# A change to a kernel

A Trainium2 kernel in raw Bass. Each change is traced through the code before it is run; then its result is given, and at the end why.

## The inputs

From the reference program:

~~~python
kernel_name = 'mk_hybrid_d1_jaxref_r8_90fca9'
~~~

The reference program's inputs, by name, type and shape:

~~~text
L0_attn_a_x: float32 [4, 1024, 128]
L0_attn_a_omega_proj_w: float32 [2016, 128]
L0_attn_a_omega_proj_b: float32 [2016]
L0_attn_a_omega_out_w: float32 [128, 64]
L0_attn_a_omega_out_b: float32 [128]
L0_attn_a_vq_proj_in_w: float32 [64, 128]
L0_attn_a_vq_proj_in_b: float32 [64]
L0_attn_a_vq_proj_out_w: float32 [128, 64]
L0_attn_a_vq_proj_out_b: float32 [128]
L0_attn_a_codebook: float32 [32, 64]
L0_attn_a_omega_mix: float32 []
L0_attn_a_vq_mix: float32 []
L0_attn_a_norm_w: float32 [128]
L0_attn_b_Wq: float32 [16, 8, 128]
L0_attn_b_bq: float32 [16, 8]
L0_attn_b_Wk: float32 [16, 8, 128]
L0_attn_b_bk: float32 [16, 8]
L0_attn_b_Wv: float32 [16, 8, 128]
L0_attn_b_bv: float32 [16, 8]
L0_attn_b_Wo: float32 [128, 128]
L0_attn_b_bo: float32 [128]
L0_ffn_router_w: float32 [8, 128]
L0_ffn_w1: float32 [8, 128, 256]
L0_ffn_w2: float32 [8, 256, 128]
~~~

## The kernel

This version passes the check below. Parts that the changes do not touch are left out, as marked.

~~~python
from contextlib import ExitStack
import concourse.bass as bass
from concourse import mybir
ALU = mybir.AluOpType
ACT = mybir.ActivationFunctionType
AX = mybir.AxisListType
F32 = mybir.dt.float32
F32R = mybir.dt.float32r
I32 = mybir.dt.int32
U32 = mybir.dt.uint32
P = 128
B, L, D = 4, 1024, 128
TPB = L // P
# ... lines 14 to 19 stand in the diff
CH = HID // P
H, DH = 16, 8
HG = 4
NG = H // HG
RB = 32
STEPS = 2 * TPB
BSTEPS = NG * STEPS
LN_EPS, RMS_EPS, NORM_EPS = 1e-5, 1e-6, 1e-12
RSQRT_MAGIC = 1597463007.0
OMEGA_HALF = OD * OD // 2
C_ID, C_NMQ, C_NMK, C_IOTA, C_ONE, C_END = 0, 128, 129, 130, 162, 163
def ds(start, n):
    return bass.ds(start, n)
# ... lines 33 to 46 left out
def hybrid_layer(nc, a, out):
    ctx = ExitStack()
    with ctx:
        def sb(name, shape, dt=F32):
            return ctx.enter_context(nc.sbuf_tensor(name, shape, dt))
        def ps(name, shape, dt=F32):
            return ctx.enter_context(nc.psum_tensor(name, shape, dt))
        def sem(name):
            return ctx.enter_context(nc.semaphore(name))
        x = sb("x", [P, B * TPB * D])
        hTh = sb("hTh", [P, 4 * BLK], F32R)
        hTl = sb("hTl", [P, 4 * BLK], F32R)
        w1h = sb("w1h", [P, E * HID], F32R)
        w1l = sb("w1l", [P, E * HID], F32R)
        w2s = sb("w2s", [P, E * CH, D])
        Km = sb("Km", [P, NG, HG, L], F32R)
        Q = sb("Q", [P, NG, L], F32R)
        PB = sb("PB", [P, 2, HG, BLK])
        SC = sb("SC", [P, 4096])
        VH = sb("VH", [P, 2048])
        Vg = sb("Vg", [P, 2, TPB, HG, RB])
        Kst = sb("Kst", [P, BLK], F32R)
        tr = sb("tr", [P, BLK], F32R)
# ... lines 70 to 74 left out
        woT = sb("woT", [P, D])
# ... lines 76 to 80 left out
        nwb = sb("nwb", [P, D])
        cbb = sb("cbb", [P, D])
        small = sb("small", [P, 64])
        ones = sb("ones", [1, P])
        wexp = sb("wexp", [P, TPK * E])
        hb = sb("hb", [P, TPK, D])
        ident = cst[:, C_ID:C_ID + P]
# ... lines 88 to 91 left out
        hTa = PB[:].rearrange("p a j n -> p (a j n)")
        w_om = SC[:]
        ob = SC[:, 0:1024].rearrange("p (t c) -> p t c", c=P)
        oT2 = SC[:, 1024:2048]
        MX = SC[:, 2048:2560].rearrange("p (t c) -> p t c", c=P)
        accS = SC[:, 2560:3072]
# ... lines 98 to 115 stand in the diff
        lg = sb("lg", [P, TPK, E])
        m8 = sb("m8", [P, TPK, 8])
        ix = sb("ix", [P, TPK, 8], U32)
        ixf = sb("ixf", [P, TPK, 2])
        dd = sb("dd", [P, TPK])
# ... lines 121 to 128 left out
        Ub = vgf[0:OD, 1024:1280].rearrange("p (b j) -> p b j", b=B)
        Nn = SC[0:OD, 2560:2816].rearrange("p (b j) -> p b j", b=B)
        Wout = vgf[0:OD, 1280:1408]
        Wouth = vgf[0:OD, 1408:1536]
        Mg = SC[:, 1536:2048].rearrange("p (b d) -> p b d", b=B)
        wpi = vgf[:, 1536:1600]
        wpo = vgf[0:VD, 1600:1728]
        code = vgf[0:VC, 1728:1792]
        coden = vgf[0:VC, 1792:1856]
        bpb = vgf[0:B, 1856:1920]
        crow = SC[0:1, 2048:2560].rearrange("p (b d) -> p b d", b=B)
        row = lgT[0:1, :].rearrange("p (k d) -> p k d", k=4)
        cbrow = vgf[0:1, 1920:2048]
# ... lines 142 to 148 left out
        ssn = sb("ssn", [VC, 2])
# ... lines 150 to 158 left out
        bvc = sb("bvc", [P, 1])
        mix = small[:, 0:1]
        vqm = small[:, 1:2]
        six = ps("six", [P, 6, BLK])
        big, s1 = six[:, 0:4], six[:, 4:6]
        se = six[:, 0:2]
        sm = six[:, 2:6].rearrange("p (r a) n -> p r (a n)", a=2)
        acc = ps("acc", [P, BLK])
# ... lines 167 to 173 stand in the diff
            "cn_ready", "cnt_done", "cnt_taken", "vsc_done", "oh_ready", "oht_done", "oht_taken", "code_done",
            "vq_ready", "crow_done", "crow_ready", "mg_ready", "cb_ready", "cbr_done", "cbr_taken", "cbb_done",
            "cbb_ready", "a2_done", "a2_sq", "t_ready", "x1_ready",
            "router_done", "lgt_stored", "lg_done", "lg_taken", "d_ready", "ed_ready",
            "hid_done", "relu_done", "sqv_done", "sqa_done", "y_done", "comb_done",
            "s2_done", "s1_done", "pv_done", "exp_done", "max_done", "acc_stored",
            "qkp_done", "qkp_taken", "qk_split", "km_stored", "mx_ready", "mxt_done", "q_shifted",
            "ot_done", "o_normed", "obt_done", "obt_stored", "wo_done", "x_added", "x_biased",
            "v_done", "v_stored", "vg_ready", "out_stored", "mx_zeroed")}
        G_ = S.__getitem__
        x_loaded = [G_(f"x{b}_loaded") for b in range(B)]
# ... lines 185 to 190 stand in the diff
            for b in range(B):
                sp.dma_start(x[:, b * L:(b + 1) * L], xv[:, b, :]).then_inc(x_loaded[b], 16)
                if b == 0:
                    sp.dma_start(cst[:], a["cst"]).then_inc(G_("cst_loaded"), 16)
            sp.dma_start(w1f.rearrange("p (e h) -> p e h", e=E),
                         a["w1"].rearrange("e d h -> d e h")).then_inc(G_("w1_loaded"), 16)
            sp.dma_start(w_om, a["w_om"]).then_inc(G_("wom_loaded"), 16)
            for dst, src in ((Wout, a["woutT"]), (wpi, a["wpiT"]), (wpo, a["wpoT"]), (code, a["cb"]),
                             (row[0:1, 0, :], a["bpo"]), (row[0:1, 1, :], a["bout"]), (row[0:1, 2, :], a["bo"]),
                             (bpc[:], a["bpi"].rearrange("a n -> n a")), (bpb, a["bpi"].broadcast_to([B, VD])),
                             (mix, a["mix"].broadcast_to([P, 1])), (vqm, a["vqm"].broadcast_to([P, 1])),
                             (nwb[:], a["nw"].broadcast_to([P, D])), (bvc[:], a["bv"].rearrange("a n -> n a"))):
                sp.dma_start(dst, src).then_inc(G_("vq_loaded"), 16)
            for dst, src in ((wqf[:, 0:NG * P], a["wqs"]), (wqf[:, NG * P:2 * NG * P], a["wks"]),
                             (rwf[:], a["rwT"])):
                sp.dma_start(dst, src).then_inc(G_("wqk_loaded"), 16)
# ... lines 207 to 225 stand in the diff
                    for j in range(HG):
                        sp.dma_start(Km[RB * j:RB * (j + 1), g, j, half * BLK:(half + 1) * BLK].bitcast(F32),
                                     Kst[RB * j:RB * (j + 1), :].bitcast(F32)).then_inc(G_("km_stored"), 16)
            sp.wait_ge(G_("km_zeroed"), 1)
            spread_keys(0, 0)
            spread_keys(1, 1)
            with sp.Fori(0, B - 1) as b:
# ... lines 233 to 237 left out
            with sp.Fori(0, B) as b:
                for u in range(2):
                    sp.wait_ge(G_("comb_done"), E * (NBLK + 2 * b + u + 1))
                    sp.dma_start(ov[:, ds(b, 1), u, :], x[:, ds(b * L + u * BLK, BLK)]
                                 .rearrange("p (o n) -> p o n", o=1)).then_inc(G_("out_stored"), 16)
            sp.wait_ge(G_("out_stored"), 16 * NBLK)
        @block.gpsimd
        def _(pl):
            pl.memset(ones[0:1, :], 1.0).then_inc(G_("fills_done"), 1)
# ... lines 247 to 250 left out
            pl.tensor_tensor(w1l[:], w1f, w1h[:].bitcast(F32), ALU.subtract).then_inc(G_("w1_split"), 1)
            pl.wait_ge(G_("wqk_loaded"), 48)
            pl.tensor_copy(rwh[:], rwf[:]).then_inc(G_("rw_split"), 1)
            pl.wait_ge(G_("rw_split"), 1)
            pl.tensor_tensor(rwl[:], rwf[:], rwh[:].bitcast(F32), ALU.subtract).then_inc(G_("rw_split"), 1)
# ... lines 256 to 258 left out
            def residual_add(n):
                pl.wait_ge(G_("t_ready"), n + 1)
                pl.tensor_tensor(x[:, n * BLK:(n + 1) * BLK], x[:, n * BLK:(n + 1) * BLK], tA[:, n % 2, :],
                                 ALU.add).then_inc(G_("x1_ready"), 1)
            for n in range(NBLK):
                residual_add(n)
            def low_part(kind, n):
                m = NBLK * (kind - 1) + n + 1
                pl.wait_ge(G_("ht_ready"), ln_count(kind, n))
                pl.tensor_tensor(hTl[:, ds((n % 4) * BLK, BLK)], hf_block(n), hTh[:, ds((n % 4) * BLK, BLK)]
                                 .bitcast(F32), ALU.subtract).then_inc(G_("hlo_ready"), 1)
                return m
            def hf_block(n):
                return VH[:, ds(1024 + (n % 2) * BLK, BLK)]
# ... lines 273 to 275 left out
            for s, (hi, lo) in enumerate(((wqh, wql), (wkh, wkl))):
                pl.tensor_copy(hi[:], wq4[:, s]).then_inc(G_("wqk_split"), 1)
                pl.wait_ge(G_("wqk_split"), 2 * s + 1)
                pl.tensor_tensor(lo[:], wq4[:, s], hi[:].bitcast(F32), ALU.subtract).then_inc(G_("wqk_split"), 1)
# ... lines 280 to 284 left out
            with pl.Fori(2, NBLK) as n:
                low_part(1, n)
            def bias_block(n):
                pl.wait_ge(G_("h_ready"), ln_count(2, n))
                xb = x[:, ds(n * BLK, BLK)].rearrange("p (t c) -> p t c", c=D)
                pl.tensor_tensor(xb, xb, cbb[:].rearrange("p (o c) -> p o c", o=1).broadcast_to([P, TPK, D]),
                                 ALU.add).then_inc(G_("x_biased"), 1)
            def group_values(g):
                v = Vst.rearrange("p (t h d) -> p t h d", t=TPB, d=DH)[:, :, HG * g:HG * (g + 1), :]
                pl.tensor_tensor(Vg[:, g % 2, :, :, 0:DH], v, one.broadcast_to([P, TPB, HG, DH]), ALU.mult).then_inc(G_("vg_ready"), 1)
# ... lines 295 to 299 left out
            pl.wait_ge(G_("cbb_ready"), 1)
# ... lines 301 to 319 left out
            attention_batch(B - 1, True)
            low_part(3, 0)
            with pl.Fori(1, NBLK) as n:
                low_part(3, n)
        @block.scalar
# ... lines 325 to 331 stand in the diff
                if n:
                    act.wait_ge(G_("a2_sq"), n)
                for i in range(TPK):
                    ins = act.activation(sqA[:, i * D:(i + 1) * D], big[:, n % 4, i * P:(i + 1) * P], ACT.Square,
                                         accum_out=ssq[:, n * TPK + i:n * TPK + i + 1])
                ins.then_inc(G_("a2_sq"), 1)
            def ht_out(kind, n, guard=None):
                act.wait_ge(G_("lnt_done"), ln_count(kind, n))
                if guard is not None:
                    act.wait_ge(*guard)
                act.activation(VH[:, ds(1024 + (n % 2) * BLK, BLK)], misc[:], ACT.Copy)
                act.activation(hTh[:, ds((n % 4) * BLK, BLK)], misc[:], ACT.Copy).then_inc(G_("ht_ready"), 1)
            def lo_free(kind, n):
                return G_("hlo_ready"), NBLK * (kind - 1) + n - 1
            def experts_block(f, n, last, beside=None):
                N = NBLK * f + n
                act.wait_ge(G_("router_done"), N + 1)
                act.activation(lgT[:], s1[0:E, 0, :], ACT.Copy).then_inc(G_("lgt_stored"), 1)
                for e in range(E):
                    for c in range(CH):
                        q = CH * e + c
                        act.wait_ge(G_("hid_done"), CH * E * N + q + 1)
                        if c == 0 and not (f == 0 and n_is(n, 0) and e < 2):
                            act.wait_ge(G_("sqv_done"), E * N + e - 1)
                        act.activation(relu_b[:, q % 4, :], big[:, q % 2, :], ACT.Relu
                                       ).then_inc(G_("relu_done"), 1)
                    act.wait_ge(G_("relu_done"), CH * E * N + CH * e + 2)
                    if not (f == 0 and n_is(n, 0) and e < 2):
                        act.wait_ge(G_("y_done"), E * N + e - 1)
                    act.activation(sq_b[:, 2 * (e % 2) + 1, :], relu_b[:, (CH * e + 1) % 4, :], ACT.Square
# ... lines 362 to 369 left out
            def n_is(n, v):
                return isinstance(n, int) and n == v
            def experts(f):
                kind = 2 * f + 1
                if f == 0:
                    act.wait_ge(G_("par_done"), 8)
                    act.wait_ge(G_("ub_loaded"), 32 * B)
                    ht_out(kind, 0)
                experts_block(f, 0, False, attention_end if f else None)
                with act.Fori(1, NBLK - 1) as n:
                    experts_block(f, n, False)
                experts_block(f, NBLK - 1, True, None if f else attention_start)
            def attention_start(e):
                if e == 0:
                    act.wait_ge(G_("attw_loaded"), 64)
                    act.activation(bqs, bqk[:, 0:NG], ACT.Copy, scale=DH ** -0.5).then_inc(G_("cb_ready"), 1)
# ... lines 386 to 393 left out
            def proj_out(count, task, g):
                act.wait_ge(G_("qkp_done"), count + task + 1)
                if not (isinstance(count, int) and count + task < 1):
# ... lines 397 to 399 left out
                act.activation(qf[:, task % 2, :], misc[:], ACT.Identity, bias=bias, scale=scale)
                act.activation(tr[:], misc[:], ACT.Identity, bias=bias, scale=scale
                               ).then_inc(G_("qkp_taken"), 1)
            def v_out(count, r):
                act.wait_ge(G_("v_done"), count + r + 1)
                act.activation(Vst[:, r * BLK:(r + 1) * BLK], misc[:], ACT.Copy).then_inc(G_("v_stored"), 1)
# ... lines 406 to 412 left out
            def output_rows(b, r):
                act.wait_ge(G_("obt_done"), 2 * b + r + 1)
                act.activation(oT2[:, r * BLK:(r + 1) * BLK], misc[:], ACT.Copy).then_inc(G_("obt_stored"), 1)
            def attention_batch(b, first, last):
                for k in range(BSTEPS):
                    g, kk = divmod(k, STEPS)
                    for j in range(HG):
                        act.wait_ge(G_("s2_done"), HG * (BSTEPS * b + k) + j + 1)
                        if j == 0 and not (first and k < 2):
                            act.wait_ge(G_("pv_done"), BSTEPS * b + k - 1)
                        act.activation(PB[:, k % 2, j, :], se[:, j % 2, :], ACT.Exp).then_inc(G_("exp_done"), 1)
                    if kk in (0, 8) and k > 0:
                        acc_out(b, k // 8 - 1, first)
                    if k == 0 and not first:
                        acc_out(b - 1, 7)
                    if k in (3, 8) and not first:
# ... lines 429 to 435 left out
                    if not last and g in (0, 1) and kk == 14:
                        ht_out(2, 2 * b + 2 + g, (G_("hlo_ready"), NBLK + 2 * b + 1 + g))
                    if last and g == 3 and kk == 9:
                        ht_out(3, 0, (G_("v_done"), 2 * B))
            def acc_out(b, i, first=False):
                act.wait_ge(G_("pv_done"), BSTEPS * b + 8 * (i + 1))
                if not (first and i == 0):
                    act.wait_ge(G_("ot_done"), 8 * b + i)
                act.activation(accS, acc[:], ACT.Copy).then_inc(G_("acc_stored"), 1)
# ... lines 445 to 451 left out
        def _(dve):
            link = Chain(dve, G_("dve_step"))
            def rsqrt(v, y, t):
                yi = y.bitcast(I32)
                link(dve.tensor_scalar(yi, v.bitcast(I32), 1, None, ALU.arith_shift_right))
                link(dve.tensor_scalar(yi, yi, -1.0, RSQRT_MAGIC, ALU.mult, ALU.add))
                for _ in range(3):
# ... lines 459 to 504 stand in the diff
            link(dve.tensor_tensor(v4n[:], v4[:], v4[:], ALU.mult))
            link(dve.reduce_sum(ssn[0:B, 1:2], v4n[:], AX.X))
            rsqrt(ssn[:], rsn[:], ntn[:])
# ... lines 508 to 536 stand in the diff
            for s in range(3):
                dve.wait_ge(G_("om_done"), s + 1)
                z = acc[0:OD, :].rearrange("p (b d) -> p b d", b=B)
                y = Mg[0:OD]
                if s == 0:
                    dve.scalar_tensor_tensor(out=y, in0=z, scalar=1.0 / 6.0, in1=over_b(Wouth.rearrange(
                        "p (o d) -> p o d", o=1)), op0=ALU.mult, op1=ALU.add).then_inc(G_("om_taken"), 1)
                elif s == 1:
                    dve.tensor_tensor(y, z, over_b(Wout.rearrange("p (o d) -> p o d", o=1)), ALU.add
# ... lines 546 to 573 stand in the diff
                if not (f == 0 and n_is(n, 0) and e == 0):
                    dve.wait_ge(G_("comb_done"), E * N + e)
                for i in range(TPK):
                    xt = x[:, ds(n * BLK + i * D, D)]
                    ins = dve.scalar_tensor_tensor(out=xt, in0=big[:, 2 + e % 2, i * D:(i + 1) * D],
                                                   scalar=wexp[:, i * E + e:i * E + e + 1], in1=xt,
                                                   op0=ALU.mult, op1=ALU.add)
                ins.then_inc(G_("comb_done"), 1)
            def top_two(N):
                dve.wait_ge(G_("lg_done"), N + 1)
                dve.tensor_copy(lg[:], s1[:, 1, 0:TPK * E].rearrange("p (t e) -> p t e", e=E)
# ... lines 585 to 590 left out
                dve.tensor_tensor(dd[:], m8[:, :, 1], m8[:, :, 0], ALU.subtract).then_inc(G_("d_ready"), 1)
# ... lines 592 to 595 left out
            def expert_weights(N):
                dve.wait_ge(G_("ed_ready"), N + 1)
                link(dve.tensor_scalar(eds[:], ed[:], 1.0, None, ALU.add))
                link(dve.reciprocal(pr[:, 0, :], eds[:]))
                link(dve.tensor_tensor(pr[:, 1, :], ed[:], pr[:, 0, :], ALU.mult))
                io = iota[:, 0:E].rearrange("p (o e) -> p o e", o=1).broadcast_to([P, TPK, E])
                for s, w in enumerate((wa, wb)):
                    ins = dve.tensor_tensor(w[:], io, ixf[:, :, s:s + 1].broadcast_to([P, TPK, E]), ALU.is_equal)
                link(ins)
                for s, w in enumerate((wa, wb)):
                    ins = dve.tensor_tensor(w[:], w[:], pr[:, s, :].rearrange("p (t o) -> p t o", o=1)
                                            .broadcast_to([P, TPK, E]), ALU.mult)
                link(ins)
                link(dve.tensor_tensor(wexp[:], wa[:].rearrange("p t e -> p (t e)"),
                                       wb[:].rearrange("p t e -> p (t e)"), ALU.add))
            def experts_block(f, n, last, beside=None):
                N = NBLK * f + n
                for e in range(E):
                    dve.wait_ge(G_("relu_done"), CH * E * N + CH * e + 1)
                    if not (f == 0 and n_is(n, 0) and e < 2):
                        dve.wait_ge(G_("y_done"), E * N + e - 1)
                    rl = relu_b[:, (CH * e) % 4, :]
                    dve.tensor_tensor(sq_b[:, 2 * (e % 2), :], rl, rl, ALU.mult).then_inc(G_("sqv_done"), 1)
                    if e == 0 and not n_is(n, 0):
# ... lines 620 to 624 left out
                        add_expert(f, n, 0)
                    if e >= 2:
                        add_expert(f, n, e - 1)
                    if not last and e == 3:
                        if f == 0:
# ... lines 630 to 644 stand in the diff
                    experts_block(f, n, False)
                    link.leave(NBLK - 2, FFN_CHAIN)
                experts_block(f, NBLK - 1, True, None if f else attention_start)
                add_expert(f, NBLK - 1, E - 1)
            def attention_start(e):
                if e == 0:
                    layer_norm(2, 0)
# ... lines 652 to 658 stand in the diff
                    split_out(0, 1, 0)
                elif e == 7:
                    split_out(0, 2, 0)
            def attention_end(e):
                if e == 0:
# ... lines 664 to 666 left out
            def split_out(count, task, g):
                dve.wait_ge(G_("qkp_taken"), count + task + 1)
                u = task // 2
                if task % 2:
                    dst, mask = Q[:, g, u * BLK:(u + 1) * BLK], nmq
                else:
                    dst, mask = Kst[:], nmk
                    if not (isinstance(count, int) and count + task == 0):
                        dve.wait_ge(G_("km_stored"), count * 32 + u * 64)
                dve.scalar_tensor_tensor(out=dst, in0=tr[:].bitcast(F32), scalar=mask, in1=qf[:, task % 2, :],
                                         op0=ALU.mult, op1=ALU.add).then_inc(G_("qk_split"), 1)
            def maxima(count, kk):
                for i in range(2):
                    t, j = kk // 2, 2 * (kk % 2) + i
                    dve.wait_ge(G_("s1_done"), count + 2 * kk + i + 1)
                    dve.reduce_max(mxp[:, t, j:j + 1], sm[:, i, :], AX.X).then_inc(G_("max_done"), 1)
            def minus_max(count, half):
# ... lines 684 to 686 left out
                link(dve.tensor_scalar(mh[:, :, :, 24].bitcast(F32R), mq, -1.0, None, ALU.mult))
                dve.scalar_tensor_tensor(out=mh[:, :, :, 25], in0=mq, scalar=-1.0, in1=mh[:, :, :, 24],
                                         op0=ALU.mult, op1=ALU.subtract).then_inc(G_("mx_ready"), 1)
            def shift_queries(count, g, half):
                dve.wait_ge(G_("mxt_done"), count + half + 1)
                qh = Q[:, g, half * BLK:(half + 1) * BLK]
                dve.tensor_tensor(qh, misc[:], qh.bitcast(F32), ALU.add).then_inc(G_("q_shifted"), 1)
            def normalise(b, i):
                g, u = i // 2, i % 2
                dve.wait_ge(G_("ot_done"), 8 * b + i + 1)
                o4 = misc[:].rearrange("p (t j r) -> p t j r", t=TPK, r=RB)
                link(dve.reciprocal(rc[:], o4[:, :, :, DH]))
                dst = ob[:, TPK * u:TPK * (u + 1), HG * DH * g:HG * DH * (g + 1)]
                dve.tensor_tensor(dst.rearrange("p t (j d) -> p t j d", d=DH), o4[:, :, :, 0:DH],
                                  rc[:].rearrange("p t (j o) -> p t j o", o=1).broadcast_to([P, TPK, HG, DH]),
                                  ALU.mult).then_inc(G_("o_normed"), 1)
# ... lines 703 to 714 left out
            def add_output(b, r):
                dve.wait_ge(G_("wo_done"), 2 * b + r + 1)
                dve.wait_ge(G_("x_biased"), 2 * b + r + 1)
                xb = x[:, ds(b * L + r * BLK, BLK)]
                dve.tensor_tensor(xb, misc[:], xb, ALU.add).then_inc(G_("x_added"), 1)
            def attention_batch(b, first, last):
                for k in range(BSTEPS):
# ... lines 722 to 724 left out
                    if k == 1 and not first:
# ... lines 726 to 730 left out
                    if k in (9, 10) and not first:
# ... lines 732 to 741 left out
                        minus_max(2 * STEPS * nxt, 0)
                    if kk == 15 and more:
                        minus_max(2 * STEPS * nxt, 1)
                    if not last and g in (0, 1):
                        n = 2 * b + 2 + g
# ... lines 747 to 753 stand in the diff
                        layer_norm(3, 0)
            attention_batch(0, True, False)
            with dve.Fori(1, B - 1) as b:
                link.enter(b - 1, ATT_CHAIN)
                attention_batch(b, False, False)
# ... lines 759 to 762 left out
        def _(pe):
            def ln_transpose(kind, n):
                pe.wait_ge(G_("h_ready"), ln_count(kind, n))
                for i in range(TPK):
                    ins = pe.transpose(misc[:, i * P:(i + 1) * P], hb[:, i, :], ident)
# ... lines 768 to 791 stand in the diff
            pe.matmul(s1[0:VD, 1, 160:160 + B], code, ohT[:], start=True, stop=True).then_inc(G_("code_done"), 1)
            pe.wait_ge(G_("vq_ready"), 1)
            for b in range(B):
                ins = pe.matmul(s1[0:1, 0, b * D:(b + 1) * D], vqT[:, b:b + 1], wpo, start=True, stop=True)
            ins.then_inc(G_("crow_done"), 1)
            pe.wait_ge(G_("ub_loaded"), 32 * B)
            pe.wait_ge(G_("ht_ready"), NBLK)
            for b in range(B):
                ins = pe.transpose(misc[0:OD, b * OD:(b + 1) * OD], Ub[:, b, :], ident[0:OD, 0:OD])
            ins.then_inc(G_("ubt_done"), 1)
            pe.wait_ge(G_("nn_ready"), 1)
            for s in range(3):
                if s:
                    pe.wait_ge(G_("om_taken"), s)
                for b in range(B):
# ... lines 807 to 818 stand in the diff
                    pe.wait_ge(G_("t_ready"), n - 3)
                for i in range(TPK):
                    T = n * TPK + i
                    pe.matmul(big[:, n % 4, i * D:(i + 1) * D], hTa[:, T * P:(T + 1) * P], Mg[:, n // 2, :],
                              start=True, stop=False)
                    ins = pe.matmul(big[:, n % 4, i * D:(i + 1) * D], ones[0:1, :], crow[0:1, n // 2, :],
                                    start=False, stop=True)
                ins.then_inc(G_("a2_done"), 1)
            def n_is(n, v):
                return isinstance(n, int) and n == v
            def three(dst, wh, wl, hoff, width=BLK):
                hh, hl = hTh[:, ds(hoff, width)], hTl[:, ds(hoff, width)]
                pe.matmul(dst, wh, hh, start=True, stop=False)
                pe.matmul(dst, wl, hh, start=False, stop=False)
                return pe.matmul(dst, wh, hl, start=False, stop=True)
            def expert_out(N, e):
                pe.wait_ge(G_("sqv_done"), E * N + e + 1)
                pe.wait_ge(G_("sqa_done"), E * N + e + 1)
                if not (n_is(N, 0) and e < 2):
                    pe.wait_ge(G_("comb_done"), E * N + e - 1)
                for i in range(TPK):
                    for c in range(CH):
                        ins = pe.matmul(big[:, 2 + e % 2, i * D:(i + 1) * D],
                                        sq_b[:, 2 * (e % 2) + c, i * P:(i + 1) * P], w2s[:, CH * e + c, :],
                                        start=(c == 0), stop=(c == CH - 1))
                ins.then_inc(G_("y_done"), 1)
            def experts_block(f, n, last, beside=None):
                N = NBLK * f + n
                hoff = (n % 4) * BLK
                pe.wait_ge(G_("hlo_ready"), 2 * NBLK * f + n + 1)
                three(s1[0:E, 0, :], rwh[:], rwl[:], hoff).then_inc(G_("router_done"), 1)
                for e in range(E):
                    if e == 1:
                        pe.wait_ge(G_("lgt_stored"), N + 1)
                        if not n_is(N, 0):
                            pe.wait_ge(G_("lg_taken"), N)
                    for c in range(CH):
                        q = CH * e + c
                        if not (n_is(N, 0) and q < 2):
                            pe.wait_ge(G_("relu_done"), CH * E * N + q - 1)
                        w = slice(q * P, (q + 1) * P)
                        three(big[:, q % 2, :], w1h[:, w], w1l[:, w], hoff).then_inc(G_("hid_done"), 1)
                    if e == 0 and not n_is(n, 0):
                        expert_out(N - 1, E - 1)
                    if e == 1:
                        for i in range(TPK):
                            ins = pe.transpose(s1[:, 1, i * E:(i + 1) * E], lgT[:, i * P:(i + 1) * P],
                                               ident[0:E, 0:E])
# ... lines 867 to 869 left out
                    if e == 6 and not last:
                        pe.wait_ge(G_("ht_ready"), ln_count(2 * f + 1, n))
                        ln_transpose(2 * f + 1, n + 1)
                    if beside:
                        beside(e)
            def experts(f):
                if f == 0:
                    pe.wait_ge(G_("rw_split"), 2)
                    pe.wait_ge(G_("w1_split"), 2)
                    pe.wait_ge(G_("w2_loaded"), 16)
                    ln_transpose(1, 0)
                experts_block(f, 0, False, attention_end if f else None)
                with pe.Fori(1, NBLK - 1) as n:
                    experts_block(f, n, False)
                experts_block(f, NBLK - 1, True, None if f else attention_start)
                expert_out(NBLK * f + NBLK - 1, E - 1)
            def attention_start(e):
                if e == 0:
                    pe.wait_ge(G_("wqk_split"), 4)
                    ln_transpose(2, 0)
                elif e == 2:
                    pe.wait_ge(G_("hlo_ready"), NBLK + 1)
# ... lines 892 to 895 left out
                elif e == 4:
                    pe.wait_ge(G_("qkp_taken"), 2)
                    ln_transpose(2, 1)
                elif e == 6:
                    pe.wait_ge(G_("hlo_ready"), NBLK + 2)
# ... lines 901 to 920 left out
            def project(count, task, g, b):
                wh, wl = ((wkh, wkl), (wqh, wql))[task % 2]
                three(misc[:], wh[:, g, :], wl[:, g, :], (b % 2) * 2 * BLK + (task // 2) * BLK
                      ).then_inc(G_("qkp_done"), 1)
            def values(r):
                for i in range(TPK):
                    ins = pe.matmul(misc[:, i * P:(i + 1) * P], hf[:, r, i * P:(i + 1) * P], wvT[:],
                                    start=True, stop=True)
                ins.then_inc(G_("v_done"), 1)
            def first_pass(count, g, kk, i):
                t, j = kk // 2, 2 * (kk % 2) + i
                if not (isinstance(count, int) and count == 0 and kk == 0):
                    pe.wait_ge(G_("max_done"), count + 2 * kk + i - 1)
                for th in range(2):
                    ins = pe.matmul(sm[:, i, th * BLK:(th + 1) * BLK], Q[:, g, t * P:(t + 1) * P],
                                    Km[:, g, j, th * BLK:(th + 1) * BLK], start=True, stop=True)
                ins.then_inc(G_("s1_done"), 1)
            def turn_maxima(count, half):
                pe.wait_ge(G_("mx_ready"), count + half + 1)
                for i in range(TPK):
                    ins = pe.transpose(misc[:, i * P:(i + 1) * P], MX[:, i, :], ident)
                ins.then_inc(G_("mxt_done"), 1)
            def turn_output(b, i):
                pe.wait_ge(G_("acc_stored"), 8 * b + i + 1)
                for t in range(TPK):
                    ins = pe.transpose(misc[:, t * P:(t + 1) * P], accS[:, t * P:(t + 1) * P], ident)
# ... lines 947 to 951 left out
            pe.wait_ge(G_("comb_done"), E * NBLK)
# ... lines 953 to 971 left out
            def output_transpose(b, r):
                for t in range(TPK):
                    ins = pe.transpose(misc[:, t * P:(t + 1) * P], ob[:, TPK * r + t, :], ident)
                ins.then_inc(G_("obt_done"), 1)
            def output_times_wo(b, r):
                if r == 0:
                    pe.wait_ge(G_("obt_stored"), 2 * b + 2)
                for t in range(TPK):
                    c = (TPK * r + t) * P
                    ins = pe.matmul(misc[:, t * P:(t + 1) * P], oT2[:, c:c + P], woT[:], start=True, stop=True)
                ins.then_inc(G_("wo_done"), 1)
            def attention_batch(b, first, last):
                prev = None if first else (G_("o_normed"), 8 * b - 1)
                for k in range(BSTEPS):
# ... lines 986 to 989 left out
                    def second_pass(j):
                        if not (first and k == 0 and j < 2):
                            pe.wait_ge(G_("exp_done"), HG * (BSTEPS * b + k) + j - 1)
                        pe.matmul(se[:, j % 2, :], Km[:, g, j, t * P:(t + 1) * P],
                                  Q[:, g, u * BLK:(u + 1) * BLK], start=True, stop=True
# ... lines 995 to 1020 left out
                    if kk in (4, 5, 6, 7) and not (last and g >= 2):
                        if g == 2 and kk == 4:
                            pe.wait_ge(G_("hlo_ready"), NBLK + 2 * b + 4)
# ... lines 1024 to 1114 left out
~~~

## The check

Each version is built for the chip and then run in the instruction-level simulator with its race detector on. The run must end, and the outputs must be finite and agree with the reference within bounds. A version can fail by a data race, a semaphore race, a deadlock, NaN or inf, wrong values, a read of memory that it has not written, or a refusal by the build. The simulator fills memory that was never written with NaN and refuses most reads of bytes that still belong to an earlier tile. The race detector takes semaphore waits and drains, with what follows from them, as order. Queue order serves between TensorE's matmuls and transposes, except in the row-tile case below; on another engine it does not order a compute instruction's write after an earlier compute instruction's read, whatever the distance. It also counts as data races, when nothing orders them, two engines on one PSUM bank and 32-partition quadrant, reads included; two matmuls from different row tiles of one tiling mode into one bank and quadrant; and two Pool instructions in which different Q7 cores both read or both write the same 16 partitions, the cores being counted from each operand's start partition. A wait on an engine's compute instruction covers its earlier compute instructions. Most reads of SBUF or PSUM bytes last written under another tensor's name are refused, padding included.

## Change 1, to the kernel above

~~~diff
--- before.py
+++ after.py
@@ -14,6 +14,8 @@
 BLK = 512
 NBLK = B * L // BLK
 TPK = BLK // P
+LNA = 4
+RMA = 2
 OD = 64
 VD, VC = 64, 32
 E, HID = 8, 256
@@ -98,18 +100,19 @@
         qf = SC[:, 3072:4096].rearrange("p (u n) -> p u n", u=2)
         tA = SC[:, 0:1024].rearrange("p (u n) -> p u n", u=2)
         sqA = SC[:, 1024:1536]
+        w2f = w2s[:].rearrange("p k d -> p (k d)")
+        hbA = w2f.rearrange("p (r t d) -> p r t d", r=LNA, d=D)
+        par_buf = (VH[:], w2f)
         Vst = VH[:, 0:1024]
         hf = VH[:, 1024:2048].rearrange("p (u n) -> p u n", u=2)
         w1f = VH[:]
         wqf = Vg[:].rearrange("p a t j r -> p (a t j r)")[:, 0:2 * NG * P]
-        st = sb("st", [P, TPK, 6])
-        mv = sb("mv", [P, TPK, 2])
-        ve = sb("ve", [P, TPK])
-        rs = sb("rs", [P, TPK])
-        nt = sb("nt", [P, TPK])
+        st = sb("st", [P, LNA * TPK, 6])
+        mv = sb("mv", [P, LNA * TPK, 2])
+        ve = sb("ve", [P, LNA * TPK])
+        rs = sb("rs", [P, LNA * TPK])
+        nt = sb("nt", [P, LNA * TPK])
         ssq = sb("ssq", [P, NBLK * TPK])
-        ve2 = sb("ve2", [P, TPK])
-        rs2 = sb("rs2", [P, TPK])
         hsum = sb("hsum", [P, NBLK])
         hm = sb("hm", [P, B])
         lgT = sb("lgT", [E, BLK])
@@ -167,7 +170,7 @@
         misc = ps("misc", [P, BLK])
         S = {n: sem(n) for n in (
             "x0_loaded", "x1_loaded", "x2_loaded", "x3_loaded", "cst_loaded", "w1_loaded", "w2_loaded",
-            "wom_loaded", "vq_loaded", "attw_loaded", "wqk_loaded", "ub_loaded", "bu_loaded",
+            "wom_loaded", "vq_loaded", "attw_loaded", "wqk_loaded", "ub_loaded", "bu0_loaded", "bu1_loaded",
             "dve_step", "h_ready", "lnt_done", "ht_ready", "hlo_ready",
             "w1_split", "rw_split", "wqk_split", "km_zeroed", "pool_zeroed", "fills_done",
             "hm_ready", "vqp_done", "par_done", "par_taken", "ubt_done", "nn_ready", "om_done", "om_taken",
@@ -185,6 +188,8 @@
         block = ctx.enter_context(nc.Block())
         def ln_count(kind, n):
             return NBLK * kind + n + 1
+        def bank_a1(n):
+            return misc[:] if n % 2 == 0 else acc[:]
         @block.sync
         def _(sp):
             xv = a["x"].rearrange("b (p i) d -> p b (i d)", p=P)
@@ -207,19 +212,21 @@
             for dst, src in ((wvT[:], a["wvT"]), (woT[:], a["woT"]), (bqk[:, 0:NG], a["bqs"]),
                              (bqk[:, NG:2 * NG], a["bks"])):
                 sp.dma_start(dst, src).then_inc(G_("attw_loaded"), 16)
-            sp.dma_start(w2s[:], a["w2"].rearrange("e (c h) d -> h (e c) d", c=CH)).then_inc(G_("w2_loaded"), 16)
             for hv in range(2):
                 if hv == 0:
                     sp.wait_ge(G_("w1_split"), 2)
                 else:
-                    sp.wait_ge(G_("ub_loaded"), 16 * B)
-                sp.dma_start(VH[32:32 + B, :], a["b_om"][:, hv * OMEGA_HALF:(hv + 1) * OMEGA_HALF]
-                             .broadcast_to([B, OMEGA_HALF])).then_inc(G_("bu_loaded"), 16)
+                    sp.wait_ge(G_("lnt_done"), NBLK)
+                sp.dma_start(par_buf[hv][32:32 + B, :], a["b_om"][:, hv * OMEGA_HALF:(hv + 1) * OMEGA_HALF]
+                             .broadcast_to([B, OMEGA_HALF])).then_inc(G_(f"bu{hv}_loaded"), 16)
+            for hv in range(2):
                 sp.wait_ge(G_("par_taken"), 4 * (hv + 1))
                 for b in range(B):
                     sp.dma_start(Ub[hv * 32:(hv + 1) * 32, b, :],
-                                 VH[b:b + 1, :].rearrange("o (i j) -> o i j", j=OD)
+                                 par_buf[hv][b:b + 1, :].rearrange("o (i j) -> o i j", j=OD)
                                  ).then_inc(G_("ub_loaded"), 16)
+            sp.wait_ge(G_("ub_loaded"), 32 * B)
+            sp.dma_start(w2s[:], a["w2"].rearrange("e (c h) d -> h (e c) d", c=CH)).then_inc(G_("w2_loaded"), 16)
             def spread_keys(done, g):
                 for half in range(2):
                     sp.wait_ge(G_("qk_split"), 4 * done + 2 * half + 1)
@@ -325,7 +332,7 @@
         def _(act):
             for n in range(NBLK):
                 act.wait_ge(G_("lnt_done"), ln_count(0, n))
-                act.activation(hTa[:, n * BLK:(n + 1) * BLK], misc[:], ACT.Copy,
+                act.activation(hTa[:, n * BLK:(n + 1) * BLK], bank_a1(n), ACT.Copy,
                                accum_out=hsum[:, n:n + 1]).then_inc(G_("ht_ready"), 1)
             for n in range(NBLK):
                 act.wait_ge(G_("a2_done"), n + 1)
@@ -459,46 +466,67 @@
                     link(dve.tensor_tensor(t, y, y, ALU.mult))
                     link(dve.scalar_tensor_tensor(out=t, in0=t, scalar=-0.5, in1=v, op0=ALU.mult, op1=ALU.mult))
                     link(dve.scalar_tensor_tensor(out=y, in0=t, scalar=1.5, in1=y, op0=ALU.add, op1=ALU.mult))
-            def ln_stats(n):
-                for i in range(TPK):
+            def ln_stats(n, tiles=TPK):
+                for i in range(tiles):
                     ins = dve.bn_stats(st[:, i, :], x[:, ds(n * BLK + i * D, D)])
                 link(ins)
                 dve.memset(pad[:], 0.0)
-                for i in range(TPK):
+                for i in range(tiles):
                     ins = dve.bn_aggr(mv[:, i, :], st[:, i, :])
                 link(ins)
-                link(dve.tensor_scalar(ve[:], mv[:, :, 1], LN_EPS, None, ALU.add))
-            def ln_norm(kind, n, first=False):
-                if not first:
+                link(dve.tensor_scalar(ve[:, 0:tiles], mv[:, 0:tiles, 1], LN_EPS, None, ALU.add))
+            def ln_rsqrt(tiles=TPK):
+                rsqrt(ve[:, 0:tiles], rs[:, 0:tiles], nt[:, 0:tiles])
+            def ln_apply(n, dst, k):
+                for i in range(TPK):
+                    c = k * TPK + i
+                    ins = dve.tensor_scalar(dst[:, i, :], x[:, ds(n * BLK + i * D, D)], mv[:, c, 0:1],
+                                            rs[:, c:c + 1], ALU.subtract, ALU.mult)
+                ins.then_inc(G_("h_ready"), 1)
+            def ln_norm(kind, n):
+                if not (kind == 1 and n_is(n, 0)):
                     dve.wait_ge(G_("lnt_done"), ln_count(kind, n) - 1)
-                for i in range(TPK):
-                    ins = dve.tensor_scalar(hb[:, i, :], x[:, ds(n * BLK + i * D, D)], mv[:, i, 0:1],
-                                            rs[:, i:i + 1], ALU.subtract, ALU.mult)
-                ins.then_inc(G_("h_ready"), 1)
-            def layer_norm(kind, n, first=False):
+                ln_apply(n, hb, 0)
+            def layer_norm(kind, n):
                 ln_stats(n)
-                rsqrt(ve[:], rs[:], nt[:])
-                ln_norm(kind, n, first)
-            for n in range(NBLK):
-                if n % 2 == 0:
-                    dve.wait_ge(x_loaded[n // 2], 16)
-                layer_norm(0, n, first=(n == 0))
+                ln_rsqrt()
+                ln_norm(kind, n)
+            def n_is(n, v):
+                return isinstance(n, int) and n == v
+            def over_b(ap):
+                return ap.broadcast_to([ap.shape[0], B, D])
+            for n in range(0, NBLK, LNA):
+                for b in range(n // 2, (n + LNA) // 2):
+                    dve.wait_ge(x_loaded[b], 16)
+                ln_stats(n, LNA * TPK)
+                ln_rsqrt(LNA * TPK)
+                for k in range(LNA):
+                    if n:
+                        dve.wait_ge(G_("lnt_done"), n + k - LNA + 1)
+                    ln_apply(n + k, hbA[:, k], k)
+                if n == 0:
+                    dve.wait_ge(G_("vq_loaded"), 13 * 16)
+                    link(dve.tensor_tensor(coden, code, code, ALU.mult))
+                    link(dve.memset(ssn[:], 1.0))
+                    link(dve.reduce_sum(ssn[:, 0:1], coden, AX.X))
+                    link(dve.tensor_scalar(row[0:1, 3, :], row[0:1, 1, :], mix[0:1, :], None, ALU.mult))
+                    link(dve.tensor_scalar(Wouth, Wout, 0.5, None, ALU.mult))
+                    dve.wait_ge(G_("cbr_done"), 1)
+                    dve.tensor_tensor(cbrow, s1[0:1, 1, 256:256 + D], row[0:1, 2, :], ALU.add
+                                      ).then_inc(G_("cbr_taken"), 1)
+            dve.wait_ge(G_("cbb_done"), 1)
+            dve.tensor_copy(cbb[:], s1[:, 0, 0:D]).then_inc(G_("cbb_ready"), 1)
             dve.wait_ge(G_("ht_ready"), NBLK)
             dve.wait_ge(G_("cst_loaded"), 16)
-            dve.wait_ge(G_("vq_loaded"), 13 * 16)
             hs2 = hsum[:].rearrange("p (b u) -> p b u", u=2)
             link(dve.tensor_tensor(hm[:], hs2[:, :, 0], hs2[:, :, 1], ALU.add))
             dve.tensor_scalar(hm[:], hm[:], 1.0 / L, None, ALU.mult).then_inc(G_("hm_ready"), 1)
-            for c in range(8):
-                if c % 4 == 0:
-                    dve.wait_ge(G_("bu_loaded"), 16 * (c // 4 + 1))
+            def omega_params(c):
+                dve.wait_ge(G_(f"bu{c // 4}_loaded"), 16)
                 dve.wait_ge(G_("par_done"), c + 1)
-                cols = slice((c % 4) * BLK, (c % 4 + 1) * BLK)
-                dve.tensor_tensor(VH[0:B, cols], big[0:B, c % 4, :], VH[32:32 + B, cols], ALU.add
+                buf, cols = par_buf[c // 4], slice((c % 4) * BLK, (c % 4 + 1) * BLK)
+                dve.tensor_tensor(buf[0:B, cols], big[0:B, c % 4, :], buf[32:32 + B, cols], ALU.add
                                   ).then_inc(G_("par_taken"), 1)
-            link(dve.tensor_tensor(coden, code, code, ALU.mult))
-            link(dve.memset(ssn[:], 1.0))
-            link(dve.reduce_sum(ssn[:, 0:1], coden, AX.X))
             dve.wait_ge(G_("vqp_done"), 1)
             link(dve.tensor_tensor(v4[:], s1[0:B, 0, 64:128], bpb, ALU.add))
             link(dve.tensor_scalar(vT[:], s1[0:VD, 0, 0:B], bpc[:, 0:1], None, ALU.add))
@@ -508,29 +536,33 @@
             link(dve.tensor_scalar(rsn[:], rsn[:], 1.0 / NORM_EPS, None, ALU.min))
             dve.tensor_scalar(coden, code, rsn[:, 0:1], None, ALU.mult)
             dve.tensor_scalar(v4n[:], v4[:], rsn[0:B, 1:2], None, ALU.mult).then_inc(G_("cn_ready"), 1)
+            for c in range(4):
+                omega_params(c)
             dve.wait_ge(G_("cnt_done"), 1)
             dve.tensor_copy(cnT[:], s1[0:VD, 1, 0:VC])
             dve.tensor_copy(vnT[:], s1[0:VD, 1, VC:VC + B]).then_inc(G_("cnt_taken"), 1)
+            omega_params(4)
+            omega_params(5)
             dve.wait_ge(G_("vsc_done"), 1)
             link(dve.tensor_copy(sc4[:], s1[0:B, 1, 64:64 + VC]))
             link(dve.max(m84[:], sc4[:]))
             link(dve.max_index(ix4[:], m84[:], sc4[:]))
             link(dve.tensor_copy(if4[:], ix4[:, 0:1]))
             dve.tensor_scalar(oh[:], iota[0:B, :], if4[:, 0:1], None, ALU.is_equal).then_inc(G_("oh_ready"), 1)
+            omega_params(6)
+            omega_params(7)
             dve.wait_ge(G_("oht_done"), 1)
             dve.tensor_copy(ohT[:], s1[0:VC, 1, 128:128 + B]).then_inc(G_("oht_taken"), 1)
             dve.wait_ge(G_("code_done"), 1)
             link(dve.tensor_tensor(vqT[:], s1[0:VD, 1, 160:160 + B], vT[:], ALU.subtract))
             dve.tensor_tensor(vqT[:], vqT[:], vT[:], ALU.add).then_inc(G_("vq_ready"), 1)
-            link(dve.tensor_scalar(row[0:1, 3, :], row[0:1, 1, :], mix[0:1, :], None, ALU.mult))
             dve.wait_ge(G_("crow_done"), 1)
-            def over_b(ap):
-                return ap.broadcast_to([ap.shape[0], B, D])
             link(dve.tensor_tensor(crow, s1[0:1, 0, :].rearrange("p (b d) -> p b d", b=B),
                                    over_b(row[0:1, 0:1, :]), ALU.add))
             dve.scalar_tensor_tensor(out=crow, in0=crow, scalar=vqm[0:1, :], in1=over_b(row[0:1, 3:4, :]),
                                      op0=ALU.mult, op1=ALU.add).then_inc(G_("crow_ready"), 1)
-            link(dve.tensor_scalar(Wouth, Wout, 0.5, None, ALU.mult))
+            idb = ident.rearrange("p (o d) -> p o d", o=1)
+            dve.tensor_copy(Mg[OD:P], over_b(idb[OD:P]))
             dve.wait_ge(G_("ubt_done"), 1)
             dve.tensor_tensor(Nn[:], misc[0:OD, 0:B * OD].rearrange("p (b j) -> p b j", b=B), Ub,
                               ALU.subtract).then_inc(G_("nn_ready"), 1)
@@ -546,28 +578,26 @@
                                       ).then_inc(G_("om_taken"), 1)
                 else:
                     link(dve.tensor_tensor(y, z, over_b(Wout.rearrange("p (o d) -> p o d", o=1)), ALU.add))
-            idb = ident.rearrange("p (o d) -> p o d", o=1)
-            dve.tensor_copy(Mg[OD:P], over_b(idb[OD:P]))
             dve.scalar_tensor_tensor(out=Mg[0:OD], in0=Mg[0:OD], scalar=mix[0:OD, :], in1=over_b(idb[0:OD]),
                                      op0=ALU.mult, op1=ALU.add).then_inc(G_("mg_ready"), 1)
-            dve.wait_ge(G_("cbr_done"), 1)
-            dve.tensor_tensor(cbrow, s1[0:1, 1, 256:256 + D], row[0:1, 2, :], ALU.add
-                              ).then_inc(G_("cbr_taken"), 1)
-            dve.wait_ge(G_("cbb_done"), 1)
-            dve.tensor_copy(cbb[:], s1[:, 0, 0:D]).then_inc(G_("cbb_ready"), 1)
-            for n in range(NBLK):
-                dve.wait_ge(G_("a2_sq"), n + 1)
-                link(dve.tensor_scalar(ve2[:], ssq[:, n * TPK:(n + 1) * TPK], 1.0 / D, RMS_EPS, ALU.mult, ALU.add))
-                rsqrt(ve2[:], rs2[:], nt[:])
-                if n >= 2:
-                    dve.wait_ge(G_("x1_ready"), n - 1)
-                for i in range(TPK):
-                    ins = dve.scalar_tensor_tensor(out=tA[:, n % 2, i * D:(i + 1) * D],
-                                                   in0=big[:, n % 4, i * D:(i + 1) * D], scalar=rs2[:, i:i + 1],
-                                                   in1=nwb[:], op0=ALU.mult, op1=ALU.mult)
-                ins.then_inc(G_("t_ready"), 1)
-            def n_is(n, v):
-                return isinstance(n, int) and n == v
+            for n in range(0, NBLK, RMA):
+                if n == NBLK - RMA:
+                    dve.wait_ge(G_("x1_ready"), 1)
+                    layer_norm(1, 0)
+                tiles = RMA * TPK
+                dve.wait_ge(G_("a2_sq"), n + RMA)
+                link(dve.tensor_scalar(ve[:, 0:tiles], ssq[:, n * TPK:n * TPK + tiles], 1.0 / D, RMS_EPS,
+                                       ALU.mult, ALU.add))
+                ln_rsqrt(tiles)
+                for k in range(RMA):
+                    if n + k >= 2:
+                        dve.wait_ge(G_("x1_ready"), n + k - 1)
+                    for i in range(TPK):
+                        c = k * TPK + i
+                        ins = dve.scalar_tensor_tensor(out=tA[:, k, i * D:(i + 1) * D],
+                                                       in0=big[:, (n + k) % 4, i * D:(i + 1) * D],
+                                                       scalar=rs[:, c:c + 1], in1=nwb[:], op0=ALU.mult, op1=ALU.mult)
+                    ins.then_inc(G_("t_ready"), 1)
             def add_expert(f, n, e):
                 N = NBLK * f + n
                 dve.wait_ge(G_("y_done"), E * N + e + 1)
@@ -630,15 +660,12 @@
                             dve.wait_ge(G_("x1_ready"), NBLK)
                         ln_stats(n + 1)
                     if not last and e == 4:
-                        rsqrt(ve[:], rs[:], nt[:])
+                        ln_rsqrt()
                     if not last and e == 5:
                         ln_norm(2 * f + 1, n + 1)
                     if beside:
                         beside(e)
             def experts(f):
-                if f == 0:
-                    dve.wait_ge(G_("x1_ready"), 1)
-                    layer_norm(1, 0)
                 experts_block(f, 0, False, attention_end if f else None)
                 with dve.Fori(1, NBLK - 1) as n:
                     link.enter(n - 1, FFN_CHAIN)
@@ -652,7 +679,7 @@
                 elif e == 2:
                     ln_stats(1)
                 elif e == 3:
-                    rsqrt(ve[:], rs[:], nt[:])
+                    ln_rsqrt()
                     ln_norm(2, 1)
                     split_out(0, 0, 0)
                 elif e == 4:
@@ -747,7 +774,7 @@
                         if kk == 8:
                             ln_stats(n)
                         if kk == 10:
-                            rsqrt(ve[:], rs[:], nt[:])
+                            ln_rsqrt()
                         if kk == 12:
                             ln_norm(2, n)
                     if last and g == 3 and kk == 4:
@@ -768,24 +795,40 @@
                 ins.then_inc(G_("lnt_done"), 1)
             pe.wait_ge(G_("cst_loaded"), 16)
             for n in range(NBLK):
-                if n:
-                    pe.wait_ge(G_("ht_ready"), n)
-                ln_transpose(0, n)
+                if n >= 2:
+                    pe.wait_ge(G_("ht_ready"), n - 1)
+                pe.wait_ge(G_("h_ready"), n + 1)
+                for i in range(TPK):
+                    ins = pe.transpose(bank_a1(n)[:, i * P:(i + 1) * P], hbA[:, n % LNA, i, :], ident)
+                ins.then_inc(G_("lnt_done"), 1)
+                if n == LNA - 1:
+                    pe.wait_ge(G_("attw_loaded"), 64)
+                    pe.wait_ge(G_("vq_loaded"), 13 * 16)
+                    pe.matmul(s1[0:1, 1, 256:256 + D], bvc[:], woT[:], start=True, stop=True
+                              ).then_inc(G_("cbr_done"), 1)
+                    pe.wait_ge(G_("cbr_taken"), 1)
+                    pe.wait_ge(G_("fills_done"), 1)
+                    pe.matmul(s1[:, 0, 0:D], ones[0:1, :], cbrow, start=True, stop=True).then_inc(G_("cbb_done"), 1)
             pe.wait_ge(G_("hm_ready"), 1)
-            pe.wait_ge(G_("vq_loaded"), 13 * 16)
             pe.matmul(s1[0:VD, 0, 0:B], wpi, hm[:], start=True, stop=True)
             pe.matmul(s1[0:B, 0, 64:128], hm[:], wpi, start=True, stop=True).then_inc(G_("vqp_done"), 1)
             pe.wait_ge(G_("wom_loaded"), 16)
-            for c in range(8):
+            def omega_params(c):
                 if c >= 4:
                     pe.wait_ge(G_("par_taken"), c - 3)
                 pe.matmul(big[0:B, c % 4, :], hm[:], w_om[:, c * BLK:(c + 1) * BLK], start=True, stop=True
                           ).then_inc(G_("par_done"), 1)
+            for c in range(4):
+                omega_params(c)
             pe.wait_ge(G_("cn_ready"), 1)
             pe.transpose(s1[0:VD, 1, 0:VC], coden, ident[0:VC, 0:VC])
             pe.transpose(s1[0:VD, 1, VC:VC + B], v4n[:], ident[0:B, 0:B]).then_inc(G_("cnt_done"), 1)
+            omega_params(4)
+            omega_params(5)
             pe.wait_ge(G_("cnt_taken"), 1)
             pe.matmul(s1[0:B, 1, 64:64 + VC], vnT[:], cnT[:], start=True, stop=True).then_inc(G_("vsc_done"), 1)
+            omega_params(6)
+            omega_params(7)
             pe.wait_ge(G_("oh_ready"), 1)
             pe.transpose(s1[0:VC, 1, 128:128 + B], oh[:], ident[0:B, 0:B]).then_inc(G_("oht_done"), 1)
             pe.wait_ge(G_("oht_taken"), 1)
@@ -807,12 +850,7 @@
                     ins = pe.matmul(acc[0:OD, b * D:(b + 1) * D], Nn[:, b, :], Wout if s == 0 else Mg[0:OD, b, :],
                                     start=True, stop=True)
                 ins.then_inc(G_("om_done"), 1)
-            pe.wait_ge(G_("attw_loaded"), 64)
-            pe.matmul(s1[0:1, 1, 256:256 + D], bvc[:], woT[:], start=True, stop=True).then_inc(G_("cbr_done"), 1)
-            pe.wait_ge(G_("cbr_taken"), 1)
             pe.wait_ge(G_("crow_ready"), 1)
-            pe.wait_ge(G_("fills_done"), 1)
-            pe.matmul(s1[:, 0, 0:D], ones[0:1, :], cbrow, start=True, stop=True).then_inc(G_("cbb_done"), 1)
             pe.wait_ge(G_("mg_ready"), 1)
             for n in range(NBLK):
                 if n >= 4:
~~~

### Trace

1. Hunks in order.
- Constants `LNA = 4`, `RMA = 2`.
- `w2f`/`hbA`/`par_buf[1]` view w2s; `st, mv, ve, rs, nt` grow to 16 tiles; `ve2, rs2` go.
- `bu_loaded` becomes `bu0_loaded`, `bu1_loaded`; `bank_a1` alternates misc and acc.
- Sync: b_om halves go to VH and w2s, Ub spreads follow, the w2 load comes last.
- Scalar: reads `bank_a1(n)`.
- Vector: LN in groups of four; cbrow, cbb, row 3, Wouth and Mg[OD:P] move earlier; omega_params interleaves with VQ; RMS in pairs; `layer_norm(1, 0)` moves into the RMS loop; `rsqrt` calls become `ln_rsqrt`.
- Tensor: transposes from hbA into two banks; cbr/cbb after block 3; omega_params interleaved.

2. Shapes. w2s has E*CH*D = 16*128 = 2048 columns; hbA needs 4*4*128 = 2048; one b_om half is OMEGA_HALF = 2048. All fit. These are views of one tensor, so no other name owns the bytes. Growth is st +288 B, mv +96, ve/rs/nt +144, less 32: about 0.5 KiB. Several allocations are left out, so the total cannot be formed.

3. First LN group, n=0. `range(0, 2)` waits x_loaded[0] and [1], covering columns 0..2047, exactly 16 tiles. ve[:,0:16] is written from mv and linked, and rsqrt links each step. Block k uses tile c = 4k+i. Group n=4 waits batches 2 and 3. Is mv rewritten under earlier `ln_apply` reads? `link(ins)` after the new bn_stats waits for an instruction later than those reads, which orders them before bn_aggr. `hbA[:, k]` is rewritten after `lnt_done >= n+k-LNA+1` = k+1, the transpose of block k.

4. Banks. PE n=0 writes misc, n=1 acc, n=2 misc after `ht_ready >= 1`, n=7 acc after ht_ready 6, the evacuation of block 5 from acc. ACT reads block n after lnt_done n+1, so PE and ACT share no bank at once. Later, ubt in misc waits `ht_ready >= NBLK`, and the om matmuls in acc follow it.

5. Does cbr/cbb in the loop deadlock? DVE raises h_ready to 4, waits vq_loaded 208, then cbr_done. PE reaches n=3 on h_ready 4 and ht_ready 2, which ACT can supply. attw and vq loads are issued before the sync queue's `w1_split` wait. PE then needs cbr_taken, given by DVE, and fills_done, raised by Pool's first memset. No cycle appears. PE continues to n=4 while DVE does group two.

6. s1 contents. cbr writes s1 bank 1 and DVE reads it before cbr_taken. cbb writes s1 bank 0; DVE copies it before the instruction raising hm_ready, and PE's next bank 0 write waits hm_ready. A wait on that instruction covers the earlier copy. Sources bvc, bo (row 2) and mix are all within vq_loaded 208. row 3 and Wouth are linked, and their readers come after.

7. Sync. bu0 goes to VH after w1_split 2. bu1 goes to w2f rows 32..35 after `lnt_done >= 8`: every hbA read is finished, and DVE's hbA writes lie behind PE's h_ready waits. DVE writes w2f rows 0..3 only after ht_ready 8 (hence lnt_done 8) and bu1_loaded. Ub DMAs read after par_taken 4 and 8. Could two increments of ub_loaded satisfy a partial wait? Only the full 32*B = 128 is waited on now. The w2 load follows it, so the Ub reads and DVE's row 32 reads are over. PE still waits w2_loaded 16 before the experts.

8. VQ and omega interleave. PE: par 0..3, cn_ready, transposes, par 4 (par_taken 1), par 5 (2), cnt_taken, vsc, par 6 (3), par 7 (4), oh_ready. DVE: cn_ready, par 0..3, cnt_done, cnt_taken, par 4, 5, vsc_done, oh_ready, par 6, 7, oht_done. Each PE wait is met by an earlier DVE step and the reverse holds. DVE's par 4 needs bu1, which waits only on the LN transposes. Bank c%4 is rewritten after its par_taken. s1 bank 1 changes hands through cn_ready, cnt_done, cnt_taken, vsc_done, oh_ready, in alternation. These operands all start at partition 0, so no second row tile enters.

9. SC overlays. w_om covers all of SC. Is the earlier `Mg[OD:P]` copy, columns 1536..2047, too soon? It follows omega_params(7), whose par_done 8 wait covers every w_om matmul. crow follows too. ident is covered by the cst_loaded wait, and input and output both start at partition 64. PE reads Mg after mg_ready, a later DVE instruction.

10. RMS pairs. n=0 waits a2_sq 2; PE fills blocks 0..3 freely. n=4 waits a2_sq 6; PE's block 5 needs t_ready 2, already raised. n=6 waits 8; block 7 needs t_ready 4, likewise. tA slot k equals (n+k)%2 since n is even; it waits x1_ready n+k-1, the residual that read that slot. For n=2, k=1 this is 2, which needs t_ready 2 only. rs is rewritten only after the linked ve write, which completes after the previous pair's reads.

11. Moved `layer_norm(1, 0)` at n=6. x block 0 is final after x1_ready 1; Pool meanwhile touches other blocks. Removed waits: its own x1_ready 1 moved along with it, and the lnt_done 8 wait is skipped for kind 1, n=0. Previously hb held block 7 of kind 0; now nothing uses hb before, so skipping is sound. h_ready becomes 9, which ln_transpose(1, 0) awaits. RMS then overwrites ve and rs: the ve link lies after `ln_apply`, ordering its rs reads before rsqrt writes. For `ln_norm(1, 1)` the condition is false and lnt_done 9 is awaited.

12. ACT `ht_out(1, 0)` writes VH from 1024 after ub_loaded 128, which implies all VH reads of omega ended. `n_is` and `over_b` are defined before their first call. Links per stats or rsqrt call are unchanged, so the per-trip chain constants still match. Any use of `bu_loaded` in left-out lines cannot be checked.

13. Weighing. No fault was found. The riskiest new access is the reuse of w2s as LN rows, b_om half and then weights; `sp.wait_ge(G_("lnt_done"), NBLK)` and the closing `ub_loaded` 32*B wait order it. The residual risk is unseen space and left-out Pool lines. The forecast is that the version passes.

Verdict before the run: it passes the check (chance of passing: 87 in 100).

### Result

The version passed the check.

## Why change 1 passed

A near version failed with a semaphore race:

~~~text
SemaphoreRace: DVE (I-4267) waits for semaphore $112 bu_loaded >= 16, which can be met by SP (I-80) (incremented it to 16) and also by SP (I-82) (incremented it to 32): on hardware the wait may pass after either.
~~~

From that version to this one:

~~~diff
--- before.py
+++ after.py
@@ -171,5 +171,5 @@
         S = {n: sem(n) for n in (
             "x0_loaded", "x1_loaded", "x2_loaded", "x3_loaded", "cst_loaded", "w1_loaded", "w2_loaded",
-            "wom_loaded", "vq_loaded", "attw_loaded", "wqk_loaded", "ub_loaded", "bu_loaded",
+            "wom_loaded", "vq_loaded", "attw_loaded", "wqk_loaded", "ub_loaded", "bu0_loaded", "bu1_loaded",
             "dve_step", "h_ready", "lnt_done", "ht_ready", "hlo_ready",
             "w1_split", "rw_split", "wqk_split", "km_zeroed", "pool_zeroed", "fills_done",
@@ -219,5 +219,5 @@
                     sp.wait_ge(G_("lnt_done"), NBLK)
                 sp.dma_start(par_buf[hv][32:32 + B, :], a["b_om"][:, hv * OMEGA_HALF:(hv + 1) * OMEGA_HALF]
-                             .broadcast_to([B, OMEGA_HALF])).then_inc(G_("bu_loaded"), 16)
+                             .broadcast_to([B, OMEGA_HALF])).then_inc(G_(f"bu{hv}_loaded"), 16)
             for hv in range(2):
                 sp.wait_ge(G_("par_taken"), 4 * (hv + 1))
@@ -523,5 +523,5 @@
             dve.tensor_scalar(hm[:], hm[:], 1.0 / L, None, ALU.mult).then_inc(G_("hm_ready"), 1)
             def omega_params(c):
-                dve.wait_ge(G_("bu_loaded"), 16 * (c // 4 + 1))
+                dve.wait_ge(G_(f"bu{c // 4}_loaded"), 16)
                 dve.wait_ge(G_("par_done"), c + 1)
                 buf, cols = par_buf[c // 4], slice((c % 4) * BLK, (c % 4 + 1) * BLK)
~~~

The easiest place to break was the pair of `b_om` loads. In the passing kernel they could share `bu_loaded`: the second sat behind `sp.wait_ge(G_("ub_loaded"), 16 * B)`, whose DMAs were issued only after `par_taken` 4. That count followed the Vector engine's wait for `bu_loaded` 16, so the second increment could not arrive early.

Change 1 removes this order. Between the two loads the sync queue now has only `sp.wait_ge(G_("lnt_done"), NBLK)`, and both loads can be in flight before `omega_params(0)` waits.

`.then_inc(G_(f"bu{hv}_loaded"), 16)` and `dve.wait_ge(G_(f"bu{c // 4}_loaded"), 16)` give each load its own semaphore, so 16 has a single source.

The near version kept one name, and its message says that `bu_loaded >= 16` can be met by SP I-80 or by SP I-82; these are likely the `hv` 0 and `hv` 1 loads.

The message states the rule. The Trainium skill's DMA page supports it for the chip: two DMAs in flight on one semaphore can fill a count before the first has fully landed. The chip case is not run.

The trace in hindsight. The forecast was right, but no step tests the deciding point. Step 1 lists the split into `bu0_loaded` and `bu1_loaded`. Step 7 asks about competing increments only for `ub_loaded`, whose closure holds: 2 * 4 * 16 = 128 = 32*B. Step 13 names the reuse of w2s as the main risk, and not the lost order between the two loads.

Step 8 is false in "bu1, which waits only on the LN transposes": that load also stands behind `sp.wait_ge(G_("w1_split"), 2)` on the same queue. No cycle is seen from this in the printed lines.

The pass settles, for the checker, the doubts about unseen space and left-out Pool lines. Step 12's chain constants rest on left-out code.

To carry over. When a change lets two DMA loads that share a semaphore be in flight together, look for the wait that used to hold the second back until the first count was consumed. If it is gone, and no wait holds the second back until the first has landed, check that each load has its own semaphore or that every wait counts both loads.
